# A change to a kernel

A Trainium2 kernel in raw Bass. Each change is traced through the code before it is run; then its result is given, and at the end why.

## The inputs

From the reference program:

~~~python
kernel_name = 'mk_decoder_preln_d1_seqx_r8_5ca915'
~~~

The reference program's inputs, by name, type and shape:

~~~text
x: float32 [8, 256, 128]
ctx_1024: float32 [8, 256, 128]
L0_attn_latent_queries: float32 [1, 64, 16, 8]
L0_attn_W_k: float32 [128, 128]
L0_attn_W_v: float32 [128, 128]
L0_attn_W_g: float32 [1024, 128]
L0_attn_W_p: float32 [128, 128]
L0_xattn_igate_kernel: float32 [384, 4]
L0_xattn_igate_bias: float32 [4]
L0_xattn_fgate_kernel: float32 [384, 4]
L0_xattn_fgate_bias: float32 [4]
L0_xattn_rms_scale: float32 [32]
L0_ffn_gate_w: float32 [8, 128]
L0_ffn_we_gate: float32 [8, 128, 128]
L0_ffn_we_up: float32 [8, 128, 128]
L0_ffn_we_down: float32 [8, 128, 128]
L0_ffn_ws_gate: float32 [256, 128]
L0_ffn_ws_up: float32 [256, 128]
L0_ffn_ws_down: float32 [128, 256]
~~~

## The kernel

This version passes the check below. Parts that the changes do not touch are left out, as marked.

~~~python
from contextlib import ExitStack
import numpy as np
import concourse.bass as bass
from concourse import mybir
ALU = mybir.AluOpType
ACT = mybir.ActivationFunctionType
AX_X = mybir.AxisListType.X
F32 = mybir.dt.float32
BF16 = mybir.dt.bfloat16
U32 = mybir.dt.uint32
F32R = mybir.dt.float32r
B, T, C = 8, 256, 128
P = 128
TT = T // P
NT = B * TT
H, L, D = 16, 64, 8
HP = H // 2
NH, HD = 4, 32
BH = B * NH
E, I = 8, 128
NSH = 2
CAP = 640
BLK = 4
NB = NT // BLK
WV = 2 * D + 1
# ... lines 26 to 32 stand in the diff
def constants():
    pos = np.concatenate([np.arange(L) + n * P for n in range(TT)]).astype(np.float32)
    inv = (np.float32(1.0) / np.float32(10000.0) ** (np.arange(0, D, 2, dtype=np.float32) / np.float32(D))).astype(np.float32)
    ang = pos[None, :] * inv[(np.arange(C) % D) // 2][:, None]
    sign = np.where(np.arange(C) % 2 == 0, -1.0, 1.0).astype(np.float32)[:, None]
    latent = np.where(np.arange(L)[None, :] <= (np.arange(P) % L)[:, None], 0.0, NEG)
    i = np.arange(P)
    return {
        "ident": np.eye(P, dtype=np.float32),
        "rope_cos": np.cos(ang).astype(np.float32),
        "rope_sin": (np.sin(ang) * sign).astype(np.float32),
        "latent_mask": np.tile(latent, (1, 8)).astype(np.float32),
        "causal_mask": np.where(i[:, None] <= i[None, :], 0.0, NEG).astype(np.float32),
        "before": (i[:, None] < i[None, :]).astype(np.float32),
        "expert_ids": np.tile(np.repeat(np.arange(E), NT)[None, :], (P, 1)).astype(np.float32),
    }
class Chain:
    def __init__(self, eng, sem):
        self.eng, self.sem, self.total, self.base, self.k = eng, sem, 0, 0, 0
    def loop(self, t, per):
        self.total += self.k
        self.base, self.per, self.k = self.total + t * per, per, 0
    def end(self, n):
        assert self.k == self.per, f"steps in the loop: {self.k}"
        self.total += n * self.per
        self.base, self.k = self.total, 0
    def count(self, ins):
        self.k += 1
        ins.then_inc(self.sem, 1)
    def wait(self):
        self.eng.wait_ge(self.sem, self.base + self.k)
    def step(self, ins):
        self.count(ins)
        self.wait()
def decoder_layer(nc, a, out):
    scale = 1.0 / float(np.sqrt(D))
    qk_scale = 1.0 / float(np.sqrt(HD))
    with ExitStack() as ctx:
        def sb(name, shape, dt=F32):
            return ctx.enter_context(nc.sbuf_tensor(name, shape, dt))
        def pb(name, shape):
            return ctx.enter_context(nc.psum_tensor(name, shape, F32))
        def sem(name):
            return ctx.enter_context(nc.semaphore(name))
        x = sb("x_res", [P, NT, C])
        warm = sb("warm", [P, 512], BF16)
        qT = sb("qT", [C, B * T])
        xT = sb("xT", [C, B * T])
        ctxT = sb("ctxT_s", [C, B * T])
        wk, wkr, wv, wp = (sb(n, [C, C]) for n in ("wk", "wkr", "wv", "wp"))
        wg = sb("wg", [C, H * L])
        qblk = sb("qblk_s", [C, HP, P])
        we_g, we_u, we_d = (sb(n, [P, E + NSH, P]) for n in ("we_g_s", "we_u_s", "we_d_s"))
        we_parts = [[sb(f"we_{w}_{p}", [P, E + NSH, P], F32R) for p in ("hi", "lo")] for w in ("g", "u")]
        x_hi, x_lo = sb("x_hi", [C, B * T], F32R), sb("x_lo", [C, B * T], F32R)
        gate_w = sb("gate_w_s", [C, 96])
        kq, kk, kv = (sb(n, [C, 2 * BH]) for n in ("kq_s", "kk_s", "kv_s"))
# ... lines 90 to 96 stand in the diff
        before, before_b = sb("before_s", [P, P]), sb("before_b", [P, P], BF16)
        ones_b, ones_f = sb("ones_b", [P, P], BF16), sb("ones_f", [P, HD])
        pick = sb("pick", [3 * BH, BH], BF16)
        pick_h, ones_h, rms_c = sb("pick_h", [C, NH]), sb("ones_h", [C, NH]), sb("rms_c", [C, 1])
        ids = sb("ids", [P, E, NT])
        minus = sb("minus", [P, TT])
        mhalf, ln_eps, rms_eps = sb("mhalf", [P, TT * NH]), sb("ln_eps", [P, TT]), sb("rms_eps", [P, TT, NH])
        bn1, bn2, bn3 = (sb(f"bn{i}", [P, TT, 6]) for i in (1, 2, 3))
        mv1, mv2 = (sb(f"mv{i}", [P, TT, 2]) for i in (1, 2))
        mv3 = [sb(f"mv3_{i}", [P, TT, 2]) for i in range(2)]
        ve1, ve2, ve3 = (sb(f"ve{i}", [P, TT]) for i in (1, 2, 3))
        rs1, rs2, rs3 = (sb(f"rs{i}", [P, TT]) for i in (1, 2, 3))
        nb1, nb2, nb3 = (sb(f"nb{i}", [P, TT]) for i in (1, 2, 3))
        xn1, xn2, xn3 = (sb(f"xn{i}", [P, TT, C]) for i in (1, 2, 3))
# ... lines 111 to 117 stand in the diff
        g_max, g_sub, g_exp = sb("g_max", [P, TT, H]), sb("g_sub", [P, TT, 1024]), sb("g_exp", [P, TT, 1024])
        eT = sb("eT", [P, HP, T])
        a_rden, a_n = sb("a_rden", [P, HP, TT]), sb("a_n", [P, HP, TT, D])
        lat = sb("lat", [P, HP, 32])
        wu, wnT = sb("wu", [P, 2, T]), sb("wnT", [C, T])
        w_rden, wn = sb("w_rden", [P, NH * HP]), sb("wn", [P, TT, C])
        gr = [sb(f"gr{i}", [2 * BH, T]) for i in range(2)]
        f_abs, f_exp, f_log = (wg[0:2 * BH, i * T:(i + 1) * T] for i in range(3))
        logf, cs, zeros, gi, m_row, em = (sb(n, [BH, T]) for n in ("logf", "cs", "zeros_r", "gi", "m_row", "em"))
        neg, neg_r = sb("neg", [BH, T + P]), sb("neg_r", [BH, T + P])
        dif, dif_r, dif_b = sb("dif", [BH, P]), sb("dif_r", [BH, P]), sb("dif_b", [BH, P], BF16)
        neg3 = [sb(f"neg3_{i}", [3 * BH, T + P], BF16) for i in range(2)]
        dif3 = [sb(f"dif3_{i}", [3 * BH, P], BF16) for i in range(2)]
        emT, giT = sb("emT", [P, TT, BH]), sb("giT", [P, BH])
        vall = sb("vall", [P, NT, C])
# ... lines 133 to 150 left out
        ps0, ps1, ps2 = pb("ps0", [P, 1024]), pb("ps1", [P, 1024]), pb("ps2", [P, 1024])
        ps3, ps4 = pb("ps3", [P, 512]), pb("ps4", [P, 512])
        x0_ld, ident_ld, x1_ld, x_ld, kv_ld, attn_ld = (sem(n) for n in ("x0_ld", "ident_ld", "x1_ld", "x_ld", "kv_ld", "attn_ld"))
        mask_ld, rows_ld, exp_ld = (sem(n) for n in ("mask_ld", "rows_ld", "exp_ld"))
        val_ld = sem("val_ld")
        out_st = sem("out_st")
        const_v = sem("const_v")
        we_p, xlo_v = sem("we_p"), sem("xlo_v")
        zero_p, warm_p = sem("zero_p"), sem("warm_p")
        wg_ld, wghi_v, wglo_v, xnlo_p = sem("wg_ld"), sem("wghi_v"), sem("wglo_v"), sem("xnlo_p")
        dve_own, act_own, pool_own = sem("dve_own"), sem("act_own"), sem("pool_own")
        kv_mm, g_mm, s_mm, pt_mm, at_mm, et_mm = (sem(n) for n in ("kv_mm", "g_mm", "s_mm", "pt_mm", "at_mm", "et_mm"))
        wt_mm, wtr_mm, wn_mm, pr_mm, xn_mm, q_mm = (sem(n) for n in ("wt_mm", "wtr_mm", "wn_mm", "pr_mm", "xn_mm", "q_mm"))
        ge_a, p_a, wu_a, wnT_a, xnT_a, pT_a, eT_a, qT_a = (sem(n) for n in ("ge_a", "p_a", "wu_a", "wnT_a", "xnT_a", "pT_a", "eT_a", "qT_a"))
# ... lines 165 to 171 stand in the diff
        var4_v, y_v, y2_p, x2_p, x3_mm, x3_a = (
            sem(n) for n in ("var4_v", "y_v", "y2_p", "x2_p", "x3_mm", "x3_a"))
        lg_mm, lsub_v, lexp_a, ohb_v, cnt_mm, comb_v = (sem(n) for n in ("lg_mm", "lsub_v", "lexp_a", "ohb_v", "cnt_mm", "comb_v"))
        gu_mm, si_a, hh_v, dn_mm, sx_v, yw_v, acc_p, fin_v = (
            sem(n) for n in ("gu_mm", "si_a", "hh_v", "dn_mm", "sx_v", "yw_v", "acc_p", "fin_v"))
        block = ctx.enter_context(nc.Block())
# ... lines 178 to 184 stand in the diff
                      (gate_bias[:], a["gate_bias"]), (rms_c[:], a["rms"][0:1, 0, :].rearrange("p c -> c p")))
        exp_loads = ((gate_w, "gate_w"), (ids, "expert_ids"), (we_g, "we_g"), (we_u, "we_u"), (we_d, "we_d"))
        tiles = lambda b: bass.ds(b * TT, TT)
        toks = lambda b: bass.ds(b * T, T)
        routed = lambda k, e: NSH * NB + k * E + e
        group_rows = ps3[0:2 * BH, 0:T]
        gates_ps = ps3[:, T + P:T + P + 2 * TT * NH]
        gate_cols = lambda v: v[:].rearrange("c (g b h) -> c g b h", g=2, b=B)[:, :, 0, :]
        GROUPS = (range(0, B - 2), range(B - 2, B))
        group_of = lambda b: int(b >= B - 2)
        score_bank = lambda h: (ps1, ps2)[h // 2][:, 512 * (h % 2):512 * (h % 2) + 512]
        halves = lambda ps, j: ps[:, 512 * (j % 2):512 * (j % 2) + 512]
        @block.sync
        def _(sp):
            sp.dma_start(x[:, 0:TT, :], x_dram[:, 0:TT, :]).then_inc(x0_ld, 16)
# ... lines 200 to 206 stand in the diff
            sp.dma_start(x[:, 2 * TT:NT, :], x_dram[:, 2 * TT:NT, :]).then_inc(x_ld, 16)
            for dst, src in rows_loads:
                sp.dma_start(dst, src).then_inc(rows_ld, 16)
            sp.dma_start(vall[:], ctx_dram[:, :, :]).then_inc(val_ld, 16)
            for dst, src in exp_loads:
                sp.dma_start(dst[:], a[src]).then_inc(exp_ld, 16)
            with sp.Fori(0, NB) as k:
                sp.wait_ge(fin_v, k + 1)
                sp.dma_start(out_dram[:, bass.ds(k * BLK, BLK), :], x[:, bass.ds(k * BLK, BLK), :]).then_inc(out_st, 16)
            sp.wait_ge(out_st, 16 * NB)
        @block.gpsimd
        def _(pool):
            own = Chain(pool, pool_own)
# ... lines 220 to 224 left out
            own.step(pool.memset(lat[:], 0.0))
            own.step(pool.memset(vaug[:], 0.0))
            for h2 in range(2):
                own.step(pool.memset(lat[64 * h2:64 * h2 + 64, :, 2 * D + h2:2 * D + h2 + 1], 1.0))
            va = vaug[:, 0:HP * TT * WV].rearrange("q (p n j) -> q p n j", p=HP, n=TT)
            for n in range(TT):
                own.step(pool.memset(va[64 * n:64 * n + 64, :, n, 2 * D:WV], 1.0))
            own.step(pool.memset(zeros[:], 0.0))
            own.step(pool.memset(ones_f[:], 1.0))
            pool.memset(ones_b[:], 1.0).then_inc(zero_p, 1)
            pool.memset(gT[:], 0.0).then_inc(gT_a, 1)
            def scale_bias(var_ready, b, mv, ve, rs, nb, applied, done):
                pool.wait_ge(var_ready, b + 1)
                if isinstance(b, int) and b > 0:
                    pool.wait_ge(applied, b)
                own.count(pool.tensor_tensor(nb, mv[:, :, 0], minus[:], ALU.mult))
                own.step(pool.tensor_tensor(ve, mv[:, :, 1], ln_eps[:], ALU.add))
                own.step(pool.tensor_tensor(rs, ve, mhalf[:, 0:TT], ALU.pow))
                pool.tensor_tensor(nb, nb, rs, ALU.mult).then_inc(done, 1)
            mh4 = mhalf[:].rearrange("p (n h) -> p n h", n=TT)
# ... lines 245 to 263 stand in the diff
            for i, (w, (hi, _)) in enumerate(zip((we_g, we_u), we_parts)):
                attn_step(B - 4 + i)
                own.count(pool.tensor_copy(hi[:], w[:]))
            attn_step(B - 2, nxt=False)
            for w, (hi, lo) in zip((we_g, we_u), we_parts):
                pool.tensor_tensor(lo[:], w[:], hi[:].bitcast(F32), ALU.subtract).then_inc(we_p, 1)
            def key_rows(i):
                pool.wait_ge(cs_v, i + 1)
                if i:
                    pool.wait_ge(giT_mm, i)
                pool.tensor_tensor(gi[:], gr[i][0:BH, :], cs[:], ALU.subtract).then_inc(gi_p, 1)
                pool.wait_ge(gi_p, i + 1)
                own.step(pool.tensor_tensor(dif[:], gi[:, P:T], gi[:, 0:P], ALU.subtract))
                own.step(pool.tensor_copy(dif_b[:], dif[:]))
                own.count(pool.tensor_copy(dif3[i][0:BH, :], dif_b[:]))
                own.step(pool.tensor_tensor(dif_r[:], dif[:], dif_b[:], ALU.subtract))
            def key_low(i):
                own.step(pool.tensor_copy(dif_b[:], dif_r[:]))
                own.step(pool.tensor_copy(dif3[i][BH:2 * BH, :], dif_b[:]))
                pool.tensor_tensor(dif3[i][2 * BH:3 * BH, :], dif_r[:], dif_b[:], ALU.subtract).then_inc(dif_p, 1)
# ... lines 284 to 289 stand in the diff
                b = t - 2
                if 0 <= b < B:
                    pool.wait_ge(var4_v, b + 1)
                    own.step(pool.tensor_tensor(ve4[:], v4[:], rms_eps[:], ALU.add))
                    own.step(pool.tensor_tensor(rs4[:], ve4[:], mh4, ALU.pow))
                    pool.wait_ge(y_v, b + 1)
                    pool.tensor_tensor(y2.rearrange("p n (h d) -> p (n h) d", h=NH), y1[:].rearrange("p n (h d) -> p (n h) d", h=NH),
                                       rs4[:].rearrange("p n h -> p (n h)").unsqueeze(2).to_broadcast([P, TT * NH, HD]),
                                       ALU.mult).then_inc(y2_p, 1)
                    pool.wait_ge(y2_p, b + 1)
                    pool.tensor_tensor(x[:, tiles(b), :], x[:, tiles(b), :], y2, ALU.add).then_inc(x2_p, 1)
                if 0 <= t - 3 < B:
                    scale_bias(var3_v, t - 3, mv3[(t - 3) % 2], ve3[:], rs3[:], nb3[:], xn3_a, rs3_p)
            for t in range(B + 3):
# ... lines 304 to 308 left out
            def sum_experts(k, first, experts=E):
                for e in range(1, experts):
# ... lines 311 to 315 left out
                    pool.tensor_tensor(acc[:], acc[:] if e > 1 else yw[0][:], yw[e % 2][:], ALU.add).then_inc(acc_p, 1)
# ... lines 317 to 321 left out
        def _(act):
# ... lines 323 to 325 left out
            for dst, src in mask_loads:
                act.dma_start(dst[:], a[src]).then_inc(mask_ld, 16)
            def copy_gates(b):
                act.wait_ge(gt_mm, b + 1)
                if isinstance(b, int) and b >= GROUPS[1][0]:
# ... lines 331 to 348 left out
            def exp_gates(b, n, first):
                act.wait_ge(gsub_v, 2 * b + n + 1)
# ... lines 351 to 353 left out
            def copy_xnT(b):
                act.wait_ge(xn_mm, b + 1)
                act.copy(xkT[:].rearrange("c (n t) -> c n t", n=TT), ps3[:, 0:T].rearrange("c (n t) -> c n t", n=TT)[:, :, 0:L])
                act.copy(xn_hi[:], ps3[:, 0:T])
                act.copy(xnT[:], ps3[:, 0:T]).then_inc(xnT_a, 1)
            def normalise(t, rs, nb, xn, ready, done):
                act.wait_ge(ready, t + 1)
                for n in range(TT):
                    ins = act.activation(xn[:, n, :], x[:, t * TT + n, :], ACT.Identity, bias=nb[:, n:n + 1], scale=rs[:, n:n + 1])
                ins.then_inc(done, 1)
            normalise(0, rs1, nb1, xn1, rs1_p, xn1_a)
            copy_xnT(0)
            act.wait_ge(zero_p, 1)
            def copy_qT(b):
                act.wait_ge(q_mm, b + 1)
# ... lines 369 to 375 stand in the diff
                    va = vaug[:, 0:HP * TT * WV].rearrange("q (p n j) -> q p n j", p=HP, n=TT)
                    act.copy(va[0:64, :, 0, 0:2 * D], vps[0:64])
                    act.copy(va[64:128, :, 1, 0:2 * D], vps[64:128]).then_inc(v_a, 1)
                if q:
                    normalise(t - 2, rs2, nb2, xn2, rs2_p, xn2_a)
                if nxt:
                    normalise(t + 1, rs1, nb1, xn1, rs1_p, xn1_a)
                if front and not tail:
                    exp_gates(t, 0, True)
                if front:
                    act.wait_ge(ssub_v, t + 1)
                    if tail:
                        act.wait_ge(pt_mm, t)
                    act.activation(prob[:], s_sub[:], ACT.Exp, scale=scale).then_inc(p_a, 1)
                if tail:
                    act.wait_ge(wt_mm, t)
# ... lines 392 to 394 left out
                if front and tail:
# ... lines 396 to 398 left out
                def copy_pT():
                    act.wait_ge(pt_mm, t + 1)
                    if tail:
# ... lines 402 to 406 left out
                gates_first = not tail
# ... lines 408 to 410 left out
                elif front:
# ... lines 412 to 415 left out
                if front:
                    if tail:
                        act.wait_ge(wt_mm, t)
# ... lines 419 to 424 left out
                if tail:
                    act.wait_ge(wn_mm, t)
                    act.copy(wnT[:], ps4[:, 0:T]).then_inc(wnT_a, 1)
                if front:
                    if nxt:
                        exp_gates(t, 1, not tail)
                    copy_eT(1, ps2)
            step(0, tail=False, q=False)
# ... lines 433 to 436 left out
            def copy_xT(b):
                act.wait_ge(x3_mm, b + 1)
                act.copy(xT[:, toks(b)], ps3[:, 0:T])
                act.copy(x_hi[:, toks(b)], ps3[:, 0:T]).then_inc(x3_a, 1)
            def copy_q_last(b):
                act.wait_ge(q_mm, b + 1)
                act.copy(qT[:, toks(b)], ps3[:, T:2 * T]).then_inc(qT_a, 1)
# ... lines 444 to 450 left out
            def copy_gi(i):
                act.wait_ge(giT_mm, i + 1)
                act.copy(giT[:, group_cols(i)], ps3[:, 2 * T - BH:2 * T][:, group_cols(i)]).then_inc(giT_a, 1)
            def copy_em(i):
                act.wait_ge(emT_mm, i + 1)
                act.copy(emT[:, :, group_cols(i)],
                         ps3[:, T:T + TT * BH].rearrange("p (n r) -> p n r", n=TT)[:, :, group_cols(i)]).then_inc(emT_a, 1)
            def evacuate(b):
# ... lines 459 to 461 left out
                act.activation(hs[:], ps3[:, 0:T], ACT.Identity, scale=rms_c[:])
                act.activation(sqT, ps3[:, 0:T], ACT.Square)
                act.copy(ss, ps3[:, T:2 * T]).then_inc(hs_a, 1)
# ... lines 465 to 496 left out
            act.wait_ge(wt_mm, B)
# ... lines 498 to 508 left out
            def silu(n, par):
                act.wait_ge(gu_mm, n + 1)
                if not (isinstance(n, int) and n < 2):
# ... lines 512 to 535 left out
        def _(dve):
            own = Chain(dve, dve_own)
            tt = dve.tensor_tensor
            def stats(b, bn):
                for n in range(TT):
                    own.count(dve.bn_stats(bn[:, n, :], x[:, b * TT + n, :]))
            def moments(bn, mv, done):
                for n in range(TT):
                    ins = dve.bn_aggr(mv[:, n, :], bn[:, n, :])
                    if n < TT - 1:
                        own.count(ins)
                ins.then_inc(done, 1)
            dve.wait_ge(x0_ld, 16)
            stats(0, bn1)
            own.wait()
# ... lines 551 to 556 left out
            for j in range(2):
                half = slice(512 * j, 512 * j + 512)
                dve.wait_ge(wghi_v, j + 1)
                tt(wg_lo[:, half], wg[:, half], wg_hi[:, half].bitcast(F32), ALU.subtract).then_inc(wglo_v, 1)
# ... lines 561 to 563 left out
            own.step(tt(rep_b[:].rearrange("p (h l) -> p h l", h=2), eye[:, 0:1, :].to_broadcast([P, 2, L]),
                        eye[:, 1:2, :].to_broadcast([P, 2, L]), ALU.add))
# ... lines 566 to 569 left out
            dve.tensor_copy(pick_h[:], ident[:].rearrange("p (h d) -> p h d", h=NH)[:, :, 0]).then_inc(const_v, 1)
            dve.tensor_reduce(ones_h[:], ident[:].rearrange("p (h d) -> p h d", h=NH), AX_X, ALU.add).then_inc(const_v, 1)
            for part in range(3):
                dve.tensor_copy(pick[BH * part:BH * part + BH], ident[0:BH, 0:BH]).then_inc(const_v, 1)
            def subtract_max(ps, n_groups, mx, dst, ready, count, used, used_count, done):
                dve.wait_ge(ready, count)
                if used is not None:
                    dve.wait_ge(used, used_count)
                v = ps[:].rearrange("p (g l) -> p g l", g=n_groups)
                own.step(dve.tensor_reduce(mx, v, AX_X, ALU.max))
                tt(dst.rearrange("p (g l) -> p g l", g=n_groups), v, mx.unsqueeze(2).to_broadcast([P, n_groups, L]),
                   ALU.subtract).then_inc(done, 1)
            def keys(b, nxt=True):
                if nxt:
# ... lines 584 to 593 stand in the diff
                dve.wait_ge(wtr_mm, t)
                w = ps4[:].rearrange("p (g j) -> p g j", j=32)
                own.step(dve.reciprocal(w_rden[:].rearrange("p (g h) -> p g h", h=2), w[:, :, 2 * D:2 * D + 2]))
                tt(wn[:].rearrange("p n (g h d) -> p (n g) h d", h=2, d=D),
                   w[:, :, 0:2 * D].rearrange("p g (h d) -> p g h d", h=2),
                   w_rden[:].rearrange("p (g h) -> p g h", h=2).unsqueeze(3).to_broadcast([P, TT * HP, 2, D]),
                   ALU.mult).then_inc(wn_v, 1)
            def attn_residual(t):
                dve.wait_ge(pr_mm, t)
                tt(x[:, tiles(t - 1), :], x[:, tiles(t - 1), :], ps4[:, 0:T].rearrange("p (n c) -> p n c", n=TT),
                   ALU.add).then_inc(x1_v, 1)
                dve.wait_ge(x1_v, t)
            def step(t, front=True, nxt=2, tail=True, between=None):
                first = not tail
                if front:
                    if first:
                        subtract_max(ps0, H, g_max[:, 0, :], g_sub[:, 0, :], g_mm, 2 * t + 1,
                                     None if first else ge_a, 2 * t - 1, gsub_v)
                    subtract_max(ps1, 16, s_max[:], s_sub[:], s_mm, t + 1, None if first else p_a, t, ssub_v)
                    if not first:
                        subtract_max(ps0, H, g_max[:, 0, :], g_sub[:, 0, :], g_mm, 2 * t + 1,
                                     None if first else ge_a, 2 * t - 1, gsub_v)
                if tail:
                    weights(t)
                if front:
                    subtract_max(ps2, H, g_max[:, 1, :], g_sub[:, 1, :], g_mm, 2 * t + 2,
                                 None if first else ge_a, 2 * t, gsub_v)
                if between:
# ... lines 622 to 632 stand in the diff
                        ins = tt(a_n[r], chunks[:, :, :, D * h2:D * h2 + D], a_rden[r].unsqueeze(3).to_broadcast([64, HP, TT, D]), ALU.mult)
# ... lines 634 to 652 stand in the diff
            def scan_rows(i):
                dve.wait_ge(flog_a, i + 1)
                own.step(dve.scalar_tensor_tensor(out=logf[:], in0=gr[i][f, :], scalar=0.0, in1=f_log[f, :],
                                                  op0=ALU.min, op1=ALU.subtract))
                if i:
                    dve.wait_ge(gi_p, i)
                dve.tensor_tensor_scan(cs[:], logf[:], zeros[:], 0.0, ALU.add, ALU.add).then_inc(cs_v, 1)
                if i:
                    dve.wait_ge(em_a, i)
                dve.tensor_tensor_scan(m_row[:], logf[:], gr[i][0:BH, :], -3.0e38, ALU.add, ALU.max).then_inc(m_v, 1)
            def neg_rows(i):
                dve.wait_ge(m_v, i + 1)
                own.count(tt(neg[:, 0:T], cs[:], m_row[:], ALU.subtract))
                own.step(tt(neg[:, T:T + P], cs[:, P:T], m_row[:, P:T], ALU.subtract))
                own.step(dve.tensor_copy(neg3[i][0:BH, :], neg[:]))
                own.step(tt(neg_r[:], neg[:], neg3[i][0:BH, :], ALU.subtract))
            def neg_low(i):
                own.step(dve.tensor_copy(neg3[i][BH:2 * BH, :], neg_r[:]))
                tt(neg3[i][2 * BH:3 * BH, :], neg_r[:], neg3[i][BH:2 * BH, :], ALU.subtract).then_inc(neg_v, 1)
            dve.wait_ge(x1_ld, 16)
            dve.wait_ge(kv_ld, 16 * len(kv_loads))
# ... lines 674 to 676 left out
            step(0, tail=False)
            dve.wait_ge(rows_ld, 16 * len(rows_loads))
            tt(kk[:], kk[:], kv[:], ALU.add).then_inc(kkv_v, 1)
            dve.tensor_scalar(rms_c[:], rms_c[:], 1.0, None, ALU.add).then_inc(kkv_v, 1)
            with dve.Fori(1, B - 2) as t:
                own.loop(t - 1, ATTN_DVE_STEPS)
# ... lines 683 to 690 left out
            def low_part(b):
                dve.wait_ge(x3_a, b + 1)
                tt(x_lo[:, toks(b)], xT[:, toks(b)], x_hi[:, toks(b)].bitcast(F32), ALU.subtract).then_inc(xlo_v, 1)
            def weigh(b, h):
# ... lines 695 to 698 left out
                dve.scalar_tensor_tensor(out=cc[b % 2][:, h, :], in0=score_bank(h)[:, 0:T + P], scalar=qk_scale,
                                         in1=decay[:, h, :], op0=ALU.mult, op1=ALU.mult).then_inc(c_v, 1)
            def normaliser(b):
# ... lines 702 to 704 left out
                own.step(tt(n4[:], heads(0), emT[:, :, NH * b:NH * b + NH], ALU.max))
                own.step(dve.tensor_scalar(n4e[:], n4[:], RMS_EPS, None, ALU.add))
                own.step(dve.reciprocal(r4[:], n4e[:]))
                own.step(tt(r4s[:], r4[:], r4[:], ALU.mult))
                if b:
                    dve.wait_ge(y2_p, b)
                dve.scalar_tensor_tensor(out=v4[:], in0=heads(1), scalar=1.0 / HD, in1=r4s[:],
                                         op0=ALU.mult, op1=ALU.mult).then_inc(var4_v, 1)
                tt(y1[:].rearrange("p n (h d) -> p (n h) d", h=NH), ps4[:, 0:T].rearrange("p (g d) -> p g d", d=HD),
                   r4[:].rearrange("p n h -> p (n h)").unsqueeze(2).to_broadcast([P, TT * NH, HD]),
                   ALU.mult).then_inc(y_v, 1)
            def mixed_moments(b):
                dve.wait_ge(x2_p, b + 1)
                stats(b, bn3)
                own.wait()
# ... lines 720 to 740 left out
            dve.wait_ge(wt_mm, B)
# ... lines 742 to 746 left out
            attn_residual(B)
            stats(B - 1, bn2)
            own.wait()
            moments(bn2, mv2, var2_v)
            dve.wait_ge(kkv_v, 2)
            def hidden(n, slot):
                dve.wait_ge(si_a, n + 1)
                if not (isinstance(n, int) and n < 4):
                    dve.wait_ge(dn_mm, n - 3)
                tt(hh[slot], halves(ps1, slot), si[slot % 2], ALU.mult).then_inc(hh_v, 1)
            def add_shared(k):
# ... lines 758 to 760 left out
                tt(xb, xb, halves(ps2, 1).rearrange("p (n c) -> p n c", n=BLK), ALU.add).then_inc(sx_v, 1)
# ... lines 762 to 781 left out
            tt(lsub, lg, bc(lmax[:]), ALU.subtract).then_inc(lsub_v, 1)
            dve.wait_ge(lexp_a, 1)
            own.step(dve.tensor_reduce(lsum[:], lexp, AX_X, ALU.add))
            own.step(dve.reciprocal(lrec[:], lsum[:]))
            own.count(tt(score, lexp, bc(lrec[:]), ALU.mult))
            own.wait()
            for n in range(NT):
                own.count(dve.max(top8[:, n, :], score[:, n, :]))
            hidden(6, 2)
            add_shared(2)
            own.wait()
            for n in range(NT):
                own.count(dve.max_index(idx8[:, n, :], top8[:, n, :], score[:, n, :]))
# ... lines 795 to 797 left out
            own.step(tt(wsum[:], top8[:, :, 0], top8[:, :, 1], ALU.add))
            own.count(dve.tensor_scalar(wsum[:], wsum[:], 1e-20, None, ALU.add))
            dve.wait_ge(exp_ld, 16 * len(exp_loads))
            for k in range(2):
                own.count(dve.tensor_copy(idxf[:, k, :], idx8[:, :, k]))
            own.wait()
            own.count(dve.reciprocal(wrec[:], wsum[:]))
            bn_ = lambda v: v.unsqueeze(1).to_broadcast([P, E, NT])
            for k, one_hot in enumerate((oh0, oh1)):
                own.step(tt(one_hot, ids[:], bn_(idxf[:, k, :]), ALU.is_equal))
            tt(ohb[:], oh0, oh1, ALU.add).then_inc(ohb_v, 1)
            hidden(routed(0, 1), 1)
            add_shared(3)
            for k in range(2):
                own.step(tt(w2[:, k, :], top8[:, :, k], wrec[:], ALU.mult))
            for k, one_hot, weight in ((0, oh0, ow0), (1, oh1, ow1)):
                own.step(tt(weight, one_hot, bn_(w2[:, k, :]), ALU.mult))
            own.step(tt(ow, ow0, ow1, ALU.add))
            def places():
# ... lines 817 to 819 left out
                own.step(dve.tensor_tensor_scan(flat(pre), flat(carry[:]), flat(tot), 0.0, ALU.mult, ALU.add))
                own.step(tt(flat(pre), flat(pre), flat(tot), ALU.subtract))
                own.step(tt(flat(pos), ps4[:, 2 * P:3 * P], flat(pre), ALU.add))
                dve.scalar_tensor_tensor(out=comb, in0=pos, scalar=float(CAP), in1=ow,
                                         op0=ALU.is_lt, op1=ALU.mult).then_inc(comb_v, 1)
                dve.wait_ge(sx_v, NB)
                dve.wait_ge(comb_v, 1)
            def weighted(k, e, first=False):
# ... lines 828 to 830 left out
                tt(yw[e % 2], halves(ps2, e).rearrange("p (n c) -> p n c", n=BLK),
                   comb[:, e, bass.ds(k * BLK, BLK)].unsqueeze(2).to_broadcast([P, BLK, C]), ALU.mult).then_inc(yw_v, 1)
            def finish(k):
                xb = x[:, bass.ds(k * BLK, BLK), :]
                dve.wait_ge(acc_p, (k + 1) * (E - 1))
                tt(xb, xb, acc, ALU.add).then_inc(fin_v, 1)
# ... lines 837 to 858 left out
            own.step(tt(xb, xb, acc, ALU.add))
            dve.wait_ge(yw_v, NB * E - 1)
            own.step(tt(xb, xb, yw[(E - 2) % 2], ALU.add))
            weighted(NB - 1, E - 1)
            dve.wait_ge(yw_v, NB * E)
            tt(xb, xb, yw[(E - 1) % 2], ALU.add).then_inc(fin_v, 1)
        @block.tensor
        def _(pe):
# ... lines 867 to 877 left out
            def gate_rows(i):
                pe.wait_ge(gT_a, GROUPS[i][-1] + 2)
                for n in range(TT):
                    ins = pe.transpose(ps3[0:2 * BH, n * P:n * P + P], gT[:, n, :], ident[:])
                ins.then_inc(gates_mm, 1)
            def transpose_em(i):
                pe.wait_ge(em_a, i + 1)
                for n in range(TT):
                    ins = pe.transpose(ps3[:, T + n * BH:T + (n + 1) * BH], em[:, n * P:(n + 1) * P], ident[0:BH, 0:BH])
                ins.then_inc(emT_mm, 1)
            def transpose_gi(i):
                pe.wait_ge(gi_p, i + 1)
                pe.transpose(ps3[:, 2 * T - BH:2 * T], gi[:, 0:P], ident[0:BH, 0:BH]).then_inc(giT_mm, 1)
            def transpose_xn(b):
                pe.wait_ge(xn1_a, b + 1)
                for n in range(TT):
                    ins = pe.transpose(ps3[:, n * P:(n + 1) * P], xn1[:, n, :], ident[:])
                ins.then_inc(xn_mm, 1)
            pe.wait_ge(warm_p, 1)
            for _ in range(WARM):
                mm(ps1[:, 0:512], warm[:, 0:P], warm[:], start=True, stop=True)
            pe.wait_ge(ident_ld, 16)
            transpose_xn(0)
            pe.wait_ge(kv_ld, 16 * len(kv_loads))
            def keys_values(b):
                pe.wait_ge(xnT_a, b + 1)
                mm(ps3[:, 0:P], wk[:], xkT[:], start=True, stop=True)
                mm(ps3[:, P:2 * P], wkr[:], xkT[:], start=True, stop=True)
                mm(ps3[:, 2 * P:3 * P], xkT[:], wv[:], start=True, stop=True).then_inc(kv_mm, 1)
            keys_values(0)
# ... lines 908 to 914 stand in the diff
                    r = 32 * (p % 4)
                    ins = mm(ps4[r:r + 32, T * (p // 4):T * (p // 4) + T], lat[:, p, :], eT[:, p, :],
                             start=True, stop=True)
                ins.then_inc(wt_mm, 1)
            def transpose_heads(t):
                pe.wait_ge(wu_a, t)
                for n in range(TT):
                    for g in range(2):
                        ins = pe.transpose(ps4[:, (2 * n + g) * P:(2 * n + g + 1) * P], wu[:, g, n * P:(n + 1) * P], ident[:])
                ins.then_inc(wtr_mm, 1)
            def transpose_wn(t):
                pe.wait_ge(wn_v, t)
                for n in range(TT):
                    ins = pe.transpose(ps4[:, n * P:(n + 1) * P], wn[:, n, :], ident[:])
# ... lines 929 to 934 left out
            def transpose_xn2(b):
                pe.wait_ge(xn2_a, b + 1)
                pe.wait_ge(gT_a, b + 1)
                for n in range(TT):
                    ins = pe.transpose(ps3[:, T + n * P:T + n * P + P], xn2[:, n, :], ident[:])
                ins.then_inc(q_mm, 1)
            def step(t, front=True, nxt=True, tail=True, q=True):
                first = not tail
                def gates(n, ps):
                    if not first:
                        pe.wait_ge(eT_a, 2 * t - 1 + n)
                    for j in range(2):
                        for i, (xp, wp_) in enumerate(((xn_hi, wg_hi), (xn_hi, wg_lo), (xn_lo, wg_hi))):
                            ins = mm(ps[:, 512 * j:512 * j + 512], xp[:, n * P:(n + 1) * P], wp_[:, 512 * j:512 * j + 512],
                                     start=(i == 0), stop=(i == 2))
                    ins.then_inc(g_mm, 1)
                if front and first:
# ... lines 952 to 958 stand in the diff
                        pe.wait_ge(attn_ld, 16 * len(attn_loads))
                    if not first:
                        pe.wait_ge(at_v, t)
                    sides = [(ps1[:, 512 * i:512 * i + 512], slice(64 * i, 64 * i + 64)) for i in range(2)]
                    for bank, rows in sides:
                        mm(bank, rep_b[rows, :], latent_mask_b[rows, :], start=True, stop=True)
                    for j in range(4):
                        for i, (bank, rows) in enumerate(sides):
                            ins = mm(bank[:, P * j:P * j + P], qblk[rows, 4 * i + j, :], kT[rows, :], start=False, stop=True,
                                     skip_group_check=True)
                    ins.then_inc(s_mm, 1)
                if front and not first:
                    pe.wait_ge(xnlo_p, t + 1)
                    gates(0, ps0)
                if tail:
                    heads(t, q)
                if q:
                    pe.wait_ge(v_a, t + 1)
                    transpose_xn2(t - 2)
                if front:
                    gates(1, ps2)
                if tail:
# ... lines 981 to 983 left out
                if nxt:
                    if q:
                        pe.wait_ge(qT_a, t - 1)
                    else:
                        pe.wait_ge(v_a, t + 1)
# ... lines 989 to 997 left out
                if front:
# ... lines 999 to 1008 left out
                if tail:
# ... lines 1010 to 1012 left out
                if front:
# ... lines 1014 to 1018 left out
                if tail:
                    project(t)
                if front:
                    transpose_gates(1, ps2)
            step(0, tail=False, q=False)
# ... lines 1024 to 1049 left out
            def weigh_values(b):
# ... lines 1051 to 1060 left out
                for src, col in ((vall, 0), (None, T)):
                    for n in range(TT):
                        for h in range(NH):
                            rows = slice(HD * h, HD * h + HD)
                            w = ones_f[:] if src is None else src[:, b * TT + n, rows]
                            m_ = cc[b % 2][:, h, 0:T] if n == 0 else cc[b % 2][:, h, T:T + P]
                            ins = mm(ps3[rows, col + n * P:col + T], w, m_, start=(n == 0 and col == 0), stop=True, skip_group_check=True)
                ins.then_inc(pv_mm, 1)
            def transpose_mixed(b):
                pe.wait_ge(hs_a, b + 1)
                if b == 0:
                    pe.wait_ge(x1_v, B)
# ... lines 1073 to 1079 left out
                for i, (src, sel) in enumerate(((ss, pick_h), (sqT, ones_h))):
                    for n in range(TT):
                        o = T + (i * TT + n) * NH
                        ins = mm(ps4[:, o:o + NH], src[:, n * P:(n + 1) * P], sel[:], start=True, stop=True, skip_group_check=True)
# ... lines 1084 to 1091 left out
            def transpose_xn3(b):
# ... lines 1093 to 1096 left out
                for n in range(TT):
                    ins = pe.transpose(ps3[:, n * P:(n + 1) * P], xn3[:, n, :], ident[:])
# ... lines 1099 to 1131 left out
            pe.wait_ge(at_v, B)
# ... lines 1133 to 1147 left out
            def up(n, e, k):
                par = e % 2
                if not (isinstance(n, int) and n < 2):
# ... lines 1151 to 1157 left out
            def down(n, e, slot, ps, add=False):
                pe.wait_ge(hh_v, n + 1)
                for m in range(BLK):
                    ins = mm(ps[:, m * P:(m + 1) * P], hh[slot][:, m * P:(m + 1) * P], we_d[:, e, :],
                             start=(m == 0 and not add), stop=True, skip_group_check=True)
                ins.then_inc(dn_mm, 1)
            def shared_down(k, js=range(NSH)):
                if k and js[0] == 0:
                    pe.wait_ge(sx_v, k)
                for j in js:
                    down(NSH * k + j, E + j, (NSH * k + j) % 4, halves(ps2, 1), add=j > 0)
# ... lines 1169 to 1233 left out
def kernel(x, ctx_1024, L0_attn_latent_queries, L0_attn_W_k, L0_attn_W_v, L0_attn_W_g, L0_attn_W_p,
# ... lines 1235 to 1240 left out
    latents = np.asarray(L0_attn_latent_queries)[0]
    qblk = np.zeros((H, D, HP, 2, L), np.float32)
    for h in range(H):
        qblk[h, :, h // 2, h % 2, :] = latents[:, h, :].T
    wkT = np.asarray(L0_attn_W_k).T
    swap = np.arange(C) ^ 1
    ik, fk = np.asarray(L0_xattn_igate_kernel), np.asarray(L0_xattn_fgate_kernel)
    def gate_kernel(part):
        g = np.zeros((C, B, 2, B, NH), np.float32)
        for b in range(B):
            g[:, b, 0, b, :] = ik[part * C:(part + 1) * C]
            g[:, b, 1, b, :] = fk[part * C:(part + 1) * C]
        return g.reshape(C, B, 2 * BH)
    gate_w = np.zeros((C, 96), np.float32)
    gate_w[:, 0:E] = np.asarray(L0_ffn_gate_w).T
    def experts(routed, shared, down):
        r, s = np.asarray(routed), np.asarray(shared)
        s = s.reshape(C, NSH, I).transpose(1, 0, 2) if down else s.reshape(NSH, I, C)
        return con(np.concatenate([r, s]).transpose(2, 0, 1))
    arrays = {
        "x": con(x), "ctx": con(ctx_1024), "ctxT": con(np.asarray(ctx_1024).reshape(B * T, C).T),
        "wkT": con(wkT), "wkrT": con(wkT[:, swap]), "wvT": con(np.asarray(L0_attn_W_v).T),
        "wgT": con(np.asarray(L0_attn_W_g).T), "wpT": con(np.asarray(L0_attn_W_p).T),
        "qblk": qblk.reshape(C, HP, P),
        "kq": gate_kernel(0), "kk": gate_kernel(1), "kv": gate_kernel(2),
        "gate_bias": con(np.concatenate([np.tile(L0_xattn_igate_bias, B), np.tile(L0_xattn_fgate_bias, B)])[:, None]),
        "rms": con(np.broadcast_to(np.tile(L0_xattn_rms_scale, NH), (P, TT, C))),
# ... lines 1268 to 1274 left out
    ins = {n: nc.dram_tensor(f"in_{n}", v.shape, mybir.dt.from_np(v.dtype), kind="ExternalInput").ap() for n, v in arrays.items()}
    out = nc.dram_tensor("out", (B, T, C), F32, kind="ExternalOutput").ap()
# ... lines 1277 to 1279 left out
~~~

## The check

Each version is built for the chip and then run in the instruction-level simulator with its race detector on. The run must end, and the outputs must be finite and agree with the reference within bounds. A version can fail by a data race, a semaphore race, a deadlock, NaN or inf, wrong values, a read of memory that it has not written, or a refusal by the build. The simulator fills memory that was never written with NaN and refuses most reads of bytes that still belong to an earlier tile.

## Change 1, to the kernel above

~~~diff
--- before.py
+++ after.py
@@ -26,7 +26,7 @@
 VCOLS = HP * TT * WV
 LN_EPS = 1e-5
 RMS_EPS = 1e-6
-ATTN_DVE_STEPS = 15
+ATTN_DVE_STEPS = 12
 MIX_DVE_STEPS = 8
 NEG = -1.0e30
 WARM = 16
@@ -90,7 +90,7 @@
         gT = sb("gT", [P, TT, 2 * BH])
         gate_bias = sb("gate_bias_s", [2 * BH, 1])
         ident, ident_b = sb("ident_s", [P, P]), sb("ident_b", [P, P], BF16)
-        cos, sin = sb("cos", [C, P]), sb("sin", [C, P])
+        turn = sb("turn", [C, 2, P])
         rep_b = sb("rep_b", [P, P], BF16)
         latent_mask, latent_mask_b = sb("latent_mask_s", [P, 512]), sb("latent_mask_b", [P, 512], BF16)
         causal, causal_b = sb("causal_s", [P, P]), sb("causal_b", [P, P], BF16)
@@ -111,7 +111,7 @@
         xnT, xkT = sb("xnT", [C, T]), sb("xkT", [C, P])
         xn_hi, xn_lo = sb("xn_hi", [C, T], F32R), sb("xn_lo", [C, T], F32R)
         wg_hi, wg_lo = sb("wg_hi", [C, H * L], F32R), sb("wg_lo", [C, H * L], F32R)
-        k1, k2, kT = sb("k1", [C, P]), sb("k2", [C, P]), sb("kT", [C, P])
+        k12, kT = sb("k12", [C, 2, P]), sb("kT", [C, P])
         vaug = sb("vaug", [P, VCOLS])
         s_max, s_work = sb("s_max", [P, 16]), sb("s_work", [P, 3, 1024])
         s_sub, prob, pT = (s_work[:, i, :] for i in range(3))
@@ -165,7 +165,7 @@
         var1_v, var2_v, var3_v = sem("var1_v"), sem("var2_v"), sem("var3_v")
         rs1_p, rs2_p, rs3_p = sem("rs1_p"), sem("rs2_p"), sem("rs3_p")
         xn1_a, xn2_a, xn3_a = sem("xn1_a"), sem("xn2_a"), sem("xn3_a")
-        kT_v, v_a, gsub_v, ssub_v, at_v, lat_v, wn_v, x1_v = (sem(n) for n in ("kT_v", "v_a", "gsub_v", "ssub_v", "at_v", "lat_v", "wn_v", "x1_v"))
+        k_v, kT_p, v_a, gsub_v, ssub_v, at_v, lat_p, wn_v, x1_v = (sem(n) for n in ("k_v", "kT_p", "v_a", "gsub_v", "ssub_v", "at_v", "lat_p", "wn_v", "x1_v"))
         kkv_v, gt_mm, gT_a, gates_mm, gr_a, flog_a, m_v, em_a, emT_mm, emT_a, cs_v, gi_p, giT_mm, giT_a, neg_v, dif_p = (
             sem(n) for n in ("kkv_v", "gt_mm", "gT_a", "gates_mm", "gr_a", "flog_a", "m_v", "em_a", "emT_mm", "emT_a", "cs_v", "gi_p", "giT_mm", "giT_a", "neg_v", "dif_p"))
         d_mm, qk_mm, d_a, c_v, pv_mm, hs_a, ht_mm = (sem(n) for n in ("d_mm", "qk_mm", "d_a", "c_v", "pv_mm", "hs_a", "ht_mm"))
@@ -178,7 +178,7 @@
         x_dram = a["x"].rearrange("b (n p) d -> p (b n) d", p=P)
         ctx_dram = a["ctx"].rearrange("b (n p) d -> p (b n) d", p=P)
         out_dram = out.rearrange("b (n p) d -> p (b n) d", p=P)
-        kv_loads = ((wk, "wkT"), (wkr, "wkrT"), (wv, "wvT"), (cos, "rope_cos"), (sin, "rope_sin"))
+        kv_loads = ((wk[:], "wkT"), (wkr[:], "wkrT"), (wv[:], "wvT"), (turn[:, 0, :], "rope_cos"), (turn[:, 1, :], "rope_sin"))
         attn_loads = ((qblk, "qblk"), (wp, "wpT"))
         mask_loads = ((latent_mask, "latent_mask"), (causal, "causal_mask"), (before, "before"))
         rows_loads = ((ctxT[:], a["ctxT"]), *((v[:], a[n][:, 0, :]) for v, n in ((kq, "kq"), (kk, "kk"), (kv, "kv"))),
@@ -200,7 +200,7 @@
             sp.dma_start(ident[:], a["ident"]).then_inc(ident_ld, 16)
             sp.dma_start(wg[:], a["wgT"]).then_inc(wg_ld, 16)
             for dst, src in kv_loads:
-                sp.dma_start(dst[:], a[src]).then_inc(kv_ld, 16)
+                sp.dma_start(dst, a[src]).then_inc(kv_ld, 16)
             sp.dma_start(x[:, TT:2 * TT, :], x_dram[:, TT:2 * TT, :]).then_inc(x1_ld, 16)
             for dst, src in attn_loads:
                 sp.dma_start(dst[:], a[src]).then_inc(attn_ld, 16)
@@ -245,19 +245,35 @@
             def low_part(b):
                 pool.wait_ge(xnT_a, b + 1)
                 pool.tensor_tensor(xn_lo[:], xnT[:], xn_hi[:].bitcast(F32), ALU.subtract).then_inc(xnlo_p, 1)
+            def turned_keys(b):
+                pool.wait_ge(k_v, b + 1)
+                if not (isinstance(b, int) and b == 0):
+                    pool.wait_ge(s_mm, b)
+                pool.tensor_tensor(kT[:], k12[:, 0, :], k12[:, 1, :], ALU.add).then_inc(kT_p, 1)
+            def latents(t):
+                pool.wait_ge(at_v, t + 1)
+                if not (isinstance(t, int) and t == 0):
+                    pool.wait_ge(wt_mm, t)
+                own.step(pool.tensor_tensor(lat[0:64, :, 0:D], a_n[0:64, :, 0, :], a_n[0:64, :, 1, :], ALU.add))
+                pool.tensor_tensor(lat[64:128, :, D:2 * D], a_n[64:128, :, 0, :], a_n[64:128, :, 1, :], ALU.add).then_inc(lat_p, 1)
+                pool.wait_ge(lat_p, t + 1)
             def attn_step(t, front=True, nxt=True, tail=True):
                 if front:
                     low_part(t + 1)
+                    turned_keys(t + 1)
                 if nxt:
                     scale_bias(var1_v, t + 2, mv1, ve1[:], rs1[:], nb1[:], xn1_a, rs1_p)
+                if front:
+                    latents(t)
                 if tail:
                     scale_bias(var2_v, t - 1, mv2, ve2[:], rs2[:], nb2[:], xn2_a, rs2_p)
             scale_bias(var1_v, 0, mv1, ve1[:], rs1[:], nb1[:], xn1_a, rs1_p)
             low_part(0)
+            turned_keys(0)
             scale_bias(var1_v, 1, mv1, ve1[:], rs1[:], nb1[:], xn1_a, rs1_p)
             attn_step(0, tail=False)
             with pool.Fori(1, B - 4) as t:
-                own.loop(t - 1, 6)
+                own.loop(t - 1, 7)
                 attn_step(t)
             own.end(B - 5)
             pool.wait_ge(exp_ld, 16 * len(exp_loads))
@@ -284,6 +300,7 @@
                 pool.wait_ge(dif_p, i + 1)
             key_rows(0)
             key_low(0)
+            latents(B - 1)
             attn_step(B - 1, front=False, nxt=False)
             attn_step(B, front=False, nxt=False)
             def mix_step(t):
@@ -369,7 +386,7 @@
                 act.copy(qT[:, toks(b)], ps3[:, T:2 * T]).then_inc(qT_a, 1)
             def step(t, front=True, nxt=True, tail=True, q=True):
                 if front:
-                    act.wait_ge(kT_v, t + 1)
+                    act.wait_ge(k_v, t + 1)
                     if tail:
                         act.wait_ge(at_mm, t)
                     vps = ps3[:, 2 * P:3 * P].rearrange("q (p j) -> q p j", p=HP)
@@ -584,10 +601,9 @@
                     stats(b + 1, bn1)
                 dve.wait_ge(kv_mm, b + 1)
                 if not (isinstance(b, int) and b == 0):
-                    dve.wait_ge(s_mm, b)
-                own.step(tt(k1[:], ps3[:, 0:P], cos[:], ALU.mult))
-                own.step(tt(k2[:], ps3[:, P:2 * P], sin[:], ALU.mult))
-                tt(kT[:], k1[:], k2[:], ALU.add).then_inc(kT_v, 1)
+                    dve.wait_ge(kT_p, b)
+                own.wait()
+                tt(k12[:], ps3[:, 0:2 * P].rearrange("p (i t) -> p i t", i=2), turn[:], ALU.mult).then_inc(k_v, 1)
                 if nxt:
                     moments(bn1, mv1, var1_v)
             def weights(t):
@@ -622,11 +638,19 @@
                     between()
                 if nxt:
                     keys(t + 1, nxt=nxt == 2)
+                if tail:
+                    attn_residual(t)
                 if front:
                     dve.wait_ge(at_mm, t + 1)
                     av = ps1[:].rearrange("q (p w) -> q p w", p=HP)
                     den = av[:, :, 0:TT * WV].rearrange("q p (n j) -> q p n j", n=TT)[:, :, :, 2 * D]
-                    own.step(dve.reciprocal(a_rden[:], den))
+                    own.count(dve.reciprocal(a_rden[:], den))
+                if tail:
+                    stats(t - 1, bn2)
+                if front:
+                    own.wait()
+                    if tail:
+                        dve.wait_ge(lat_p, t)
                     for h2 in range(2):
                         r = slice(64 * h2, 64 * h2 + 64)
                         chunks = av[r, :, 0:TT * WV].rearrange("q p (n j) -> q p n j", n=TT)
@@ -634,19 +658,6 @@
                         if h2 < 1:
                             own.count(ins)
                     ins.then_inc(at_v, 1)
-                if tail:
-                    attn_residual(t)
-                if front:
-                    own.wait()
-                    dve.wait_ge(at_v, t + 1)
-                    if tail:
-                        dve.wait_ge(wt_mm, t)
-                    own.count(tt(lat[0:64, :, 0:D], a_n[0:64, :, 0, :], a_n[0:64, :, 1, :], ALU.add))
-                if tail:
-                    stats(t - 1, bn2)
-                    own.wait()
-                if front:
-                    tt(lat[64:128, :, D:2 * D], a_n[64:128, :, 0, :], a_n[64:128, :, 1, :], ALU.add).then_inc(lat_v, 1)
                 if tail:
                     moments(bn2, mv2, var2_v)
             f = slice(BH, 2 * BH)
@@ -908,7 +919,7 @@
             pe.wait_ge(wglo_v, 2)
             def heads(t, later):
                 pe.wait_ge(eT_a, 2 * t)
-                pe.wait_ge(lat_v, t)
+                pe.wait_ge(lat_p, t)
                 if later:
                     pe.wait_ge(x1_v, t - 1)
                 for p in range(HP):
@@ -952,7 +963,7 @@
                     pe.wait_ge(xnlo_p, t + 1)
                     gates(0, ps0)
                 if front:
-                    pe.wait_ge(kT_v, t + 1)
+                    pe.wait_ge(kT_p, t + 1)
                     if first:
                         pe.wait_ge(const_v, 5)
                         pe.wait_ge(zero_p, 1)
~~~

### Trace

1. The diff, in order.
   - ATTN_DVE_STEPS goes from 15 to 12.
   - cos and sin become `turn` [C,2,P]; k1 and k2 become `k12` [C,2,P].
   - Semaphores: kT_v becomes k_v and kT_p, and lat_v becomes lat_p.
   - kv_loads now holds access patterns, and the DMA uses `dst` directly.
   - Pool gains `turned_keys` (k12 to kT) and `latents` (a_n to lat). They are called in attn_step, before the loop, and once after key_low(0). The loop count goes from 6 to 7.
   - ACT waits k_v instead of kT_v.
   - DVE `keys` becomes one multiply from ps3. In `step`, attn_residual and stats move earlier, and the lat adds and their waits disappear.
   - PE waits lat_p and kT_p.

2. DVE step count. A loop trip has tail, front and nxt=2. The three subtract_max give 3, the weights reciprocal 1, stats(bn1) 2, moments(bn1) 1, the a_rden reciprocal 1, the first a_n multiply 1, stats(bn2) 2 and moments(bn2) 1. That is 12. The old body added k1, k2 and the first lat add: 15. The constant agrees and the assert in `end` holds.

3. Pool step count. Each scale_bias counts 3 (nb, ve, rs), so two give 6, and `latents` adds one own.step: 7. turned_keys adds none. Fori(1,4) has 3 trips, and `own.end(B - 5)` is 3.

4. Does the new `keys` leave stats(bn1) unfinished before moments? `own.wait()` stands between them and waits the whole chain, so bn1 is complete. The multiply has one PSUM input, ps3[:, 0:256] viewed [128,2,128], and `turn` of the same shape in SBUF. That is legal for VectorE: the Trainium skill's PSUM page allows one PSUM tensor input.

5. Who writes `turn`? Both halves are DMA loads under kv_ld, and DVE waits `16 * len(kv_loads)`, still five loads. Sizes of turn and k12 equal the pairs they replace.

6. k12 and kT reuse. k12 for key b is overwritten after DVE's `dve.wait_ge(kT_p, b)`, that is, after Pool read key b-1. Pool reads k12 after k_v >= b+1. kT is overwritten after `pool.wait_ge(s_mm, b)`; PE reads it after kT_p >= t+1. For b=0 both reuse waits are rightly absent; for b=1 they are 1; for b=7 they are 7. All are covered.

7. ACT now waits k_v before reading ps3[:, 256:384], in the same bank DVE reads. k_v >= t+1 is raised by the only DVE read of ps3 there, so no collision follows. PE's transpose_xn2 into ps3 waits v_a, behind that ACT copy.

8. a_n handoff. DVE writes a_n in two multiplies: rows 0:64 counted on dve_own, rows 64:128 on at_v. Pool waits only at_v >= t+1. Are rows 0:64 then complete? The skill calls the Vector queue strict FIFO with completion increments; the later multiply's completion follows the earlier one. moments hands mv to Pool in exactly that form: the first bn_aggr is on own, the last on `done`. The reads are ordered.

9. a_n reuse and lat reuse. DVE writes a_n for t after `dve.wait_ge(lat_p, t)`, so latents(t-1) has finished both reads: its first add is an own.step, its second raises lat_p. lat for t is written after wt_mm >= t, so heads(t) has read the former one. PE reads after lat_p >= t. The initial lat memsets are own.step on Pool itself. Shapes: lat[0:64,:,0:8] is [64,8,8], as is a_n[0:64,:,0,:].

10. Removed DVE waits: s_mm in keys, at_v and wt_mm before the lat adds. Did at_v protect a_rden? The next reciprocal follows subtract_max(ps1), which waits s_mm >= t+2; PE issued those scores after at_v >= t+1. Covered.

11. stats(bn2) before moments(bn2). The own.wait now sits under `if front`. The printed tail-only end writes its own stats, wait and moments at line 748 on. Does mv2 stay protected from Pool's scale_bias(t-2)? ACT normalise(t-2) waits rs2_p >= t-1 and precedes ACT's prob work of step t, which at_mm >= t+1 needs; DVE waits that before moments. Covered.

12. Cycles in the steady loop. At t=2 DVE now waits pr_mm >= 2 before raising at_v=3. PE's project(2) needs wnT, hence wn_v from weights(2), earlier on DVE; heads(2) needs lat_p=2, from latents(1), which needs at_v=2 from step 1. No printed PE or ACT wait before project(2) needs at_v=3. On Pool, attn_step(1) needs k_v=3 and var1_v=4, which DVE raises in step(1), and s_mm=2, which PE raises in step(1); k_v=3 needs kT_p=2, from attn_step(0). Scores of step 1 need kT_p=2 too. Then latents(1) needs wt_mm=1, from heads(1), which needs lat_p=1. No cycle.

13. The end of Pool. `latents(B - 1)` stands after key_rows(0) and key_low(0). So lat_p=8 comes after cs_v=1, which needs scan_rows(0), flog_a and gate_rows(0). If PE issued heads(8) before gate_rows(0), this would close a cycle. gate_rows(0) needs gT_a=7, hence batch 5's xn2, from scale_bias in attn_step(6), which precedes key_rows(0). The call sites on PE, ACT and DVE are in left-out lines. What is printed has the DVE and ACT waits on `wt_mm, B` far behind the steps, and PE waiting `at_v, B` late, which fits heads(8) coming after the group-0 rows. Nothing printed closes the cycle.

14. For t=7 DVE's lat_p wait is 7, from attn_step(6), before the key rows, so step(7) itself does not depend on the late call.

15. attn_residual moved earlier reads ps4 after pr_mm and raises x1_v no later than before; stats follows its x1_v wait. The two Pool adds use SBUF only, with equal start partitions.

16. The riskiest new access is the Pool read of a_n with its reuse, closed by `pool.wait_ge(at_v, t + 1)` and `dve.wait_ge(lat_p, t)`. What remains is the placement of latents(B-1) against unseen PE order, a possible hang only. The forecast is a pass.

Verdict before the run: it passes the check (chance of passing: 82 in 100).

### Result

The version passed the check. It also gave the right result on a Trainium2 chip.

## Why change 1 passed

A near version failed with a data race:

~~~text
RaceCondition: Serialization hazard (Pool instruction with Q7 core 0 reading SBUF partitions 64-79 then Pool instruction with Q7 core 4 reading SBUF partitions 64-79): the earlier instruction is Pool instruction #46 and engine Pool is only synchronized with Pool instructions through #45 when the current instruction issues; two Q7 cores both reading, or both writing, the same 16 SBUF partitions at the same time can corrupt data and hang the Pool engine (seen on trn2 hardware). Make the Pool engine wait for the earlier instruction's completion before it issues the current one.
Earlier instruction:
[cut]
~~~

From that version to this one:

~~~diff
--- before.py
+++ after.py
@@ -257,4 +257,5 @@
                 own.step(pool.tensor_tensor(lat[0:64, :, 0:D], a_n[0:64, :, 0, :], a_n[0:64, :, 1, :], ALU.add))
                 pool.tensor_tensor(lat[64:128, :, D:2 * D], a_n[64:128, :, 0, :], a_n[64:128, :, 1, :], ALU.add).then_inc(lat_p, 1)
+                pool.wait_ge(lat_p, t + 1)
             def attn_step(t, front=True, nxt=True, tail=True):
                 if front:
~~~

The fragile place is the second add in `latents`. Its operands start at partition 64, and Q7 cores are counted from the operand's start, so core 0 serves 64-79. A Pool instruction that starts at partition 0 and spans 128 partitions has core 4 on the same 64-79. The rule comes from the message: two cores reading the same 16 partitions at once can corrupt data and hang the engine, so Pool must wait for the earlier instruction's completion. The skill's GPSIMD page adds that consecutive Pool instructions are no barrier between cores.

The line that keeps it right is `pool.wait_ge(lat_p, t + 1)`, directly after the add that raises `lat_p`. The near version lacks only that line and fails with core 0 then core 4 on partitions 64-79. Its earlier instruction is that add, since the line that removes the fault waits only for `lat_p`, which that add raises; the later one is likely the next full-width Pool op, such as `xn_lo` in `low_part` or `nb` in `scale_bias` (the cut message names neither).

The `a_n` handoff holds too: Pool reads after `pool.wait_ge(at_v, t + 1)`, and DVE rewrites after `dve.wait_ge(lat_p, t)`. The counts agree: 12 DVE steps and 7 Pool steps per trip.

The trace in hindsight. The forecast was right. Steps 2, 3, 6 and 9 carry it: 12 DVE steps, 7 Pool steps, and the reuse of `k12`, `kT`, `a_n` and `lat` recount as stated. The real hazard was never examined. Step 15 closed the Pool adds with "equal start partitions" but did not ask which cores a start of 64 engages against a neighbour starting at 0, and no step gave a reason for the wait after the second add. Step 13 rested on the left-out PE, ACT and DVE call sites; the passing run settles that the late `latents(B - 1)` closes no cycle. Step 8's reliance on FIFO completion raised no error in the simulator, and the chip result was right.

To carry over. When work moved to Pool uses operands starting above partition 0, map the Q7 cores from that start and check that a completion wait separates it from a neighbouring Pool instruction whose different cores touch the same 16 partitions.
